# Routed window attention block followed by a convolutional selective state-space block

A Trainium2 kernel in Tile, and a series of changes to it. Each change is traced through the code, then its result is given.

`Layer0` runs, per image, a depthwise position convolution, layer norm, window-routed attention and an MLP, and stores its result in the DRAM tiles `x1`; `Layer1` reads `x1`, convolves it, scans eight-step token sequences as units of up to 256, and group-normalises into `out`. Both are Python generators, and `network` interleaves the code they emit while `need` makes `Layer0` finish the rows that a convolution reads. The tensor engine writes three PSUM pools, the vector and scalar engines read them, gpsimd multiplies SBUF tiles, and all loads and stores go through `nc.sync`. Tile accesses and slot counts order the engines, and `ActOrder` adds edges that group the scalar engine's exp, silu and gelu runs. While one unit advances through its steps, `steps` prepares the next unit's `stack` and `dbc`, and `tokens` prepares two units further on.

## The kernel

This version passes the check below.

~~~python
from contextlib import ExitStack
import numpy as np
import concourse.bass as bass
import concourse.tile as tile
from concourse import mybir
from concourse._compat import with_exitstack
F32 = mybir.dt.float32
F32R = mybir.dt.float32r
U32 = mybir.dt.uint32
AF = mybir.ActivationFunctionType
ALU = mybir.AluOpType
AX = mybir.AxisListType
PSUM = bass.MemoryType.PSUM
P = 128
H = W = 56
HW = H * W
WIN = 7
NW = WIN * WIN
WP = 64
BLK = 448
NBLK = HW // BLK
UNITS = 13
HEADS = 4
HD = 32
TOPK = 4
SCALE = P ** -0.5
LN_EPS = 1e-6
GN_EPS = 1e-5
EXP_LN = "natural_log_exp_and_others"
ST = 5
STACK = 3
PS0 = 3
PS1 = 1
LEAD = 0.6
L0_WEIGHT = 200.0
SLOTS = ((0, 0), (0, 1), (0, 3), (1, 3))
ROUNDS = ((0, 0), (0, 1), (1, -1), (1, 1), (2, 0), (3, -1), (3, 1), (4, 0))
VW = W + 4
VR = 64
VN = 8 * VW + 4
VS = 1
_PERM = np.concatenate([np.arange(0, P, 2), np.arange(1, P, 2)])
def _vectors(cols):
    return np.ascontiguousarray(np.stack(cols, axis=1))
def _depthwise(w, taps):
    own = np.arange(32)
    out = np.zeros((len(taps[0]), 32, len(taps), 4, 32), np.float32)
    for r, slots in enumerate(taps):
        for s, tap in enumerate(slots):
            if tap is not None:
                for cb in range(4):
                    out[s, own, r, cb, own] = w[32 * cb : 32 * cb + 32, tap[0], tap[1]]
    return out.reshape(-1, len(taps), 4, 32)
def _taps3():
    return [[(s, r) for s in range(3)] for r in range(3)]
def _taps5():
    seen, taps = set(), []
    for oy, ox in ROUNDS:
        taps.append([])
        for sy, sx in SLOTS:
            tap = (oy + sy, ox + sx)
            new = tap not in seen and all(0 <= v < 5 for v in tap)
            seen |= {tap} if new else set()
            taps[-1].append(tap if new else None)
    assert len(seen) == 25
    return taps
def _layer0_arrays(w):
    c = np.ascontiguousarray
    qkv = w["qkv_w"][_PERM].reshape(P, 3, P)
    vec = [w["pos_b"][_PERM], w["ln1_g"][_PERM], w["ln1_b"][_PERM], w["lepe_b"], w["wo_b"][_PERM]]
    vec += [w["ln2_g"][_PERM], w["ln2_b"][_PERM], w["mlp_b2"][_PERM]]
    vec += [*w["qkv_b"].reshape(3, P), *w["mlp_b1"].reshape(3, P)]
    return {
        "a_pos": _depthwise(w["pos_w"][_PERM][:, 0], _taps3()),
        "a_lepe": _depthwise(w["lepe_w"][:, 0], _taps5()),
        "a_qkv": c(qkv),
        "a_wo": c(w["wo_w"][:, _PERM]),
        "a_w1": c(w["mlp_w1"][_PERM].reshape(P, 3, P)),
        "a_w2": c(w["mlp_w2"][:, _PERM].reshape(3, P, P).transpose(1, 0, 2)),
        "a_vec": _vectors(vec),
    }
def _layer0_constants():
    mean = np.full((P, P), 1.0 / P, np.float32)
    centre = np.zeros((P, 3, 3), np.float32)
    centre[:, 1, 1] = 1.0
    head = np.arange(P) // HD % 2
    return {
        "k_ident": np.eye(P, dtype=np.float32),
        "k_mean": mean,
        "k_centre": np.eye(P, dtype=np.float32) - mean,
        "k_res": _depthwise(centre, _taps3()),
        "k_head": np.stack([head == 0, head == 1], axis=1).astype(np.float32),
    }
def _layer1_arrays(w):
    cw = w["conv_w"][_PERM][:, _PERM]
    conv = cw.transpose(1, 2, 3, 0).reshape(P, 9, P)
    inp = w["in_proj_w"]
    kern = w["conv1d_w"][:, 0, :]
    wx = np.zeros((8, 16, 8, 32), np.float32)
    kx = np.zeros((8, 16, 8, 32), np.float32)
    wz = np.zeros((8, 16, 8, 32), np.float32)
    for l in range(8):
        wz[l, :, l, :] = inp[32:].T
        for k in range(4):
            src = l - 3 + k
            if src >= 0:
                wx[src, :, l, :] = inp[:32].T
                kx[src, :, l, :] = kern[:, k][None, :]
    xp = w["x_proj_w"]
    wp = np.zeros((4, 32, 2, 4, 32), np.float32)
    wo = np.zeros((4, 32, 4, 16), np.float32)
    for l in range(4):
        wp[l, :, 0, l, :] = xp[0][:, None]
        wp[l, :, 1, l, :] = xp[1:].T
        wo[l, :, l, :] = w["out_proj_w"].T
    vec = [w["conv_b"][_PERM], w["gn_w"][_PERM], w["gn_b"][_PERM]]
    vec += [np.tile(w[k], 4) for k in ("conv1d_b", "dt_proj_b", "D")]
    row = np.concatenate([np.tile(w["dt_proj_w"][:, 0], 4), w["A_log"].reshape(-1)])
    c = np.ascontiguousarray
    return {
        "b_conv": c(conv),
        "b_wx": wx.reshape(P, 256),
        "b_kx": kx.reshape(P, 256),
        "b_wz": wz.reshape(P, 256),
        "b_wp": wp.reshape(P, 256),
        "b_wo": wo.reshape(P, 64),
        "b_vec": _vectors(vec),
        "b_row": c(np.broadcast_to(row, (P, row.size))),
    }
def _layer1_constants():
    group = _PERM // 32
    gmask = (group[:, None] == group[None, :]).astype(np.float32) / 32.0
    own = np.zeros((4, 32, 32, 16), np.float32)
    for d in range(32):
        own[:, d, d] = 1.0
    return {"k_ident": np.eye(P, dtype=np.float32), "k_gmask": gmask, "k_own": own.reshape(P, 512)}
def _load(nc, pool, ap, name):
    t = pool.tile(list(ap.shape), F32, tag=name, name=name)
    nc.sync.dma_start(t, ap)
    return t
class ActOrder:
    def __init__(self, tc):
        self.tc = tc
        self.set, self.first, self.run = None, None, []
    def __call__(self, name, ins):
        if name != self.set:
            first = ins
            if name == "exp":
                first = self.tc.nc.scalar.preload_act_table_set(EXP_LN)
                self._after(ins, first)
            for other in self.run:
                self._after(first, other)
            self.set, self.first, self.run = name, first, []
        else:
            self._after(ins, self.first)
        self.run.append(ins)
    def _after(self, ins, other):
        self.tc.add_manual_dep(
            ins.ins, other.ins.name,
            mybir.DependencyInfo(mybir.DependencyClass.NoSync, mybir.DependencyReason.DATA),
            reason="table sets",
        )
class Layer0:
    def __init__(self, ctx, tc, act, x, t, x1):
        self.tc, self.nc, self.act, self.x1 = tc, tc.nc, act, x1
        nc = tc.nc
        self.NB = x.shape[0]
        self.xv = x.rearrange("b (q j two) h w -> b two j q (h w)", q=2, two=2)
        cst = ctx.enter_context(tc.tile_pool(name="l0c", bufs=1))
        self.w = ctx.enter_context(tc.tile_pool(name="l0w", bufs=1))
        self.ps = ctx.enter_context(tc.tile_pool(name="l0p", bufs=PS0, space=PSUM))
        self.dram = ctx.enter_context(tc.tile_pool(name="l0d", bufs=2, space=bass.MemoryType.DRAM))
        fix = ctx.enter_context(tc.tile_pool(name="l0f", bufs=1, space=bass.MemoryType.DRAM))
        self.pos = _load(nc, cst, t["a_pos"], "pos")
        self.lep = _load(nc, cst, t["a_lepe"], "lep")
        self.wqkv = wqkv = _load(nc, cst, t["a_qkv"], "wqkv")
        self.wo = _load(nc, cst, t["a_wo"], "wo0")
        self.wm1 = wm1 = _load(nc, cst, t["a_w1"], "wm1")
        self.wm2 = _load(nc, cst, t["a_w2"], "wm2")
        vec = _load(nc, cst, t["a_vec"], "vec0")
        self.ident = _load(nc, cst, t["k_ident"], "ident0")
        self.mean = _load(nc, cst, t["k_mean"], "mean")
        self.centre = _load(nc, cst, t["k_centre"], "centre")
        head = _load(nc, cst, t["k_head"], "head")
        self.pos_b, ln1_g, ln1_b, self.lepe_b, self.wo_b, ln2_g, ln2_b, self.mlp_b2 = (
            vec[:, i : i + 1] for i in range(8)
        )
        self.bias = bias = cst.tile([P, 6], F32, tag="bias", name="bias")
        pb = self.tile_ps([P, 6], "pb")
        for i in range(6):
            w, b = (wqkv[:, i, :], ln1_b) if i < 3 else (wm1[:, i - 3, :], ln2_b)
            nc.tensor.matmul(pb[:, i : i + 1], lhsT=w, rhs=b, start=True, stop=True)
        nc.vector.tensor_add(bias, pb, vec[:, 8:14])
        nc.vector.tensor_scalar_mul(wqkv, wqkv, ln1_g)
        nc.vector.tensor_scalar_mul(wm1, wm1, ln2_g)
        self.qsb = cst.tile([P, 2, 2], F32, tag="qsb", name="qsb")
        nc.vector.tensor_scalar_mul(self.qsb[:, 0, :], head, SCALE)
        nc.vector.tensor_scalar_mul(self.qsb[:, 1, :], self.qsb[:, 0, :], bias[:, 0:1])
        self.qk64 = cst.tile([P, 2], F32, tag="qk64", name="qk64")
        nc.vector.tensor_scalar_mul(self.qk64, bias[:, 0:2], float(WP))
        self.eps = cst.tile([P, 1], F32, tag="eps0", name="eps0")
        nc.vector.memset(self.eps, LN_EPS)
        self.vd = [fix.tile([P, VR, VW], F32, tag=f"vd{k}", name=f"vd{k}") for k in range(2)]
        with tc.tile_pool(name="l0i", bufs=1) as w1:
            res = _load(nc, w1, t["k_res"], "res_k")
            nc.vector.tensor_add(self.pos, self.pos, res)
            zero = w1.tile([P, 8, VW], F32, tag="zero", name="zero")
            nc.gpsimd.memset(zero, 0.0)
            for vd in self.vd:
                for r in range(0, VR, 8):
                    nc.sync.dma_start(vd[:, r : r + 8], zero)
        self.q = cst.tile([P, WIN, 2, 2, WP], F32, tag="q", name="q")
        nc.gpsimd.memset(self.q, 0.0)
        self.mlps = []
        self.done = set()
    def tile_ps(self, shape, name):
        return self.ps.tile(shape, F32, tag="a", name=name)
    def blk(self, tag, name, bufs=2):
        return self.w.tile([P, BLK], F32, tag=tag, name=name, bufs=bufs)
    def load(self, b, i):
        xs = self.w.tile([96, 4, 8, W], F32, tag="xs", name=f"xs_{b}_{i}", bufs=1)
        for s in range(3):
            rows = slice(32 * s, 32 * s + 32)
            r0, r1 = max(0, 1 - s - 8 * i), min(8, H + 1 - s - 8 * i)
            at = (8 * i + s - 1 + r0) * W
            if r0 > 0:
                self.nc.gpsimd.memset(xs[rows, :, 0:r0], 0.0)
            if r1 < 8:
                self.nc.gpsimd.memset(xs[rows, :, r1:8], 0.0)
            for two in range(2):
                self.nc.sync.dma_start(
                    xs[rows, 2 * two : 2 * two + 2, r0:r1].rearrange("p q h w -> p q (h w)"),
                    self.xv[b, two][:, :, at : at + (r1 - r0) * W],
                )
        return xs
    def position(self, b, i, xs, xhd):
        nc = self.nc
        pp = self.tile_ps([P, 8, W], f"pp_{b}_{i}")
        for r in (1, 0, 2):
            c0, c1 = max(0, 1 - r), min(W, W + 1 - r)
            for cb in range(4):
                nc.tensor.matmul(
                    pp[32 * cb : 32 * cb + 32, :, c0:c1], lhsT=self.pos[:, r, cb, :],
                    rhs=xs[:, cb, :, c0 + r - 1 : c1 + r - 1], start=(r == 1), stop=(r == 2),
                )
        xh = self.blk("xh", f"xh_{b}_{i}")
        nc.scalar.activation(xh, pp.rearrange("p h w -> p (h w)"), AF.Identity, bias=self.pos_b)
        nc.sync.dma_start(xhd[:, i * BLK : (i + 1) * BLK], xh)
        return xh
    def normed(self, n, src, out, windows):
        nc, act = self.nc, self.act
        pc = self.tile_ps([P, BLK], f"pc0_{n}")
        nc.tensor.matmul(pc, lhsT=self.centre, rhs=src, start=True, stop=True)
        sq = self.blk("sq", f"sq_{n}", 1)
        nc.scalar.activation(sq, pc, AF.Square)
        pv = self.tile_ps([P, BLK], f"pvar_{n}")
        nc.tensor.matmul(pv, lhsT=self.mean, rhs=sq, start=True, stop=True)
        rstd = self.blk("rstd", f"rstd_{n}", 1)
        act(rstd, pv, AF.Ln, "exp", bias=self.eps)
        act(rstd, rstd, AF.Exp, "exp", scale=-0.5)
        if windows:
            by_row = "c (r w x) -> c w r x"
            nc.vector.tensor_mul(
                out.rearrange("c (w r x) -> c w r x", w=WIN, r=8),
                pc.rearrange(by_row, r=8, w=WIN),
                rstd.rearrange(by_row, r=8, w=WIN),
            )
        else:
            nc.vector.tensor_mul(out, pc, rstd)
    def project(self, b, i, y, ysum, qd, kvd, vd):
        nc = self.nc
        n = f"{b}_{i}"
        nc.vector.tensor_reduce(
            ysum[:, WIN * i : WIN * i + WIN], y.rearrange("c (w p) -> c w p", p=WP), AX.X, ALU.add
        )
        q = self.w.tile([P, WIN, 2, WP], F32, tag="qkv", name=f"q_{n}", bufs=2)
        kv = self.w.tile([P, WIN, 2, WP], F32, tag="qkv", name=f"kv_{n}", bufs=2)
        vr = self.blk("vr", f"vr_{n}", 1)
        for s in range(3):
            pq = self.tile_ps([P, BLK], f"pq_{n}_{s}")
            nc.tensor.matmul(pq, lhsT=self.wqkv[:, s, :], rhs=y, start=True, stop=True)
            src = pq.rearrange("c (w p) -> c w p", p=WP)
            if s == 0:
                for k in range(2):
                    nc.scalar.activation(
                        q[:, :, k, :], src, AF.Identity,
                        scale=self.qsb[:, 0, k : k + 1], bias=self.qsb[:, 1, k : k + 1],
                    )
            else:
                nc.vector.tensor_scalar_add(kv[:, :, s - 1, :], src, self.bias[:, s : s + 1])
            if s == 2:
                nc.scalar.activation(
                    vr.rearrange("c (r w x) -> c w r x", r=8, w=WIN),
                    pq.rearrange("c (w r x) -> c w r x", w=WIN, r=8),
                    AF.Identity, bias=self.bias[:, 2:3],
                )
            yield 1
        wins = slice(WIN * i, WIN * i + WIN)
        nc.sync.dma_start(qd[:, wins], q)
        nc.sync.dma_start(kvd[:, wins], kv)
        nc.sync.dma_start(vd[:, 8 * i + 3 : 8 * i + 11, 2 : W + 2], vr.rearrange("c (h w) -> c h w", w=W))
    def route(self, b, ysum):
        nc = self.nc
        qk = self.w.tile([P, 2, NW], F32, tag="qk", name=f"qk_{b}")
        for s in range(2):
            ps = self.tile_ps([P, NW], f"pqk_{b}_{s}")
            nc.tensor.matmul(ps, lhsT=self.wqkv[:, s, :], rhs=ysum, start=True, stop=True)
            nc.vector.tensor_scalar_add(qk[:, s, :], ps, self.qk64[:, s : s + 1])
        pl = self.tile_ps([NW, NW], f"pl_{b}")
        nc.tensor.matmul(pl, lhsT=qk[:, 0, :], rhs=qk[:, 1, :], start=True, stop=True)
        logits = self.w.tile([NW, NW], F32, tag="logits", name=f"logits_{b}")
        nc.vector.tensor_copy(logits, pl)
        top = self.w.tile([NW, 8], F32, tag="top", name=f"top_{b}")
        ix = self.w.tile([NW, 8], U32, tag="ix", name=f"ix_{b}", bufs=2)
        nc.vector.max(top, logits)
        nc.vector.max_index(ix, top, logits)
        nc.vector.tensor_scalar_min(ix, ix, NW - 1)
        return ix
    def queries(self, i, qd, k):
        for p in range(2):
            rows = slice(64 * p, 64 * p + 64)
            self.nc.sync.dma_start(self.q[rows, k, p], qd[rows, WIN * i + k.start : WIN * i + k.stop])
    def row_load(self, b, i, xhd, vd):
        nc = self.nc
        n = f"{b}_{i}"
        xh = self.blk("xh", f"xhr_{n}")
        nc.sync.dma_start(xh, xhd[:, i * BLK : (i + 1) * BLK])
        return xh, [self.shifted(b, i, 0, vd)]
    def shifted(self, b, i, half, vd):
        vs = self.w.tile([P, 4, VN], F32, tag="vs", name=f"vs_{b}_{i}_{half}", bufs=VS)
        flat = vd.rearrange("(cb j) r w -> j cb (r w)", cb=4)
        for s, (sy, sx) in enumerate(SLOTS):
            at = (8 * i + 4 * half + sy + 1) * VW + sx - 1
            self.nc.sync.dma_start(vs[32 * s : 32 * s + 32], flat[:, :, at : at + VN])
        return vs
    def lepe(self, b, i, half, vs, out):
        nc = self.nc
        pe = self.tile_ps([P, 4, W], f"ple_{b}_{i}_{half}")
        last = len(ROUNDS) - 1
        for k, (oy, ox) in enumerate(ROUNDS):
            at = oy * VW + ox + 1
            for cb in range(4):
                nc.tensor.matmul(
                    pe[32 * cb : 32 * cb + 32], lhsT=self.lep[:, k, cb, :],
                    rhs=vs[:, cb, at : at + 4 * VW].rearrange("p (h w) -> p h w", w=VW)[:, :, 0:W],
                    start=(k == 0), stop=(k == last),
                )
        cut = slice(4 * W * half, 4 * W * half + 4 * W)
        nc.scalar.activation(out[:, cut], pe.rearrange("p h w -> p (h w)"), AF.Identity, bias=self.lepe_b)
    def gather(self, n, w, kvd, ix):
        nc = self.nc
        sel = self.w.tile([P, 2, TOPK, WP], F32, tag="sel", name=f"sel_{n}", bufs=3)
        _, vs = nc.values_load_multi_w_load_instructions(
            ix[w : w + 1, 0:TOPK], engines=(mybir.EngineType.SP,), min_val=0, max_val=NW - 1,
            skip_runtime_bounds_check_because="the indices are at most 48",
        )
        for j in range(TOPK):
            nc.sync.dma_start(
                sel[:, :, j, :], kvd[:, bass.ds(vs[j], 1)].rearrange("c o s p -> c (o s) p")
            )
        return sel
    def scores(self, n, q, sel):
        nc, act = self.nc, self.act
        pv = self.tile_ps([P, 2, P], f"pvt_{n}")
        ps = self.tile_ps([P, 2, 256], f"ps_{n}")
        for p in range(2):
            nc.tensor.matmul(
                ps[:, p, :], lhsT=q[:, p].rearrange("c s p -> c (s p)"), rhs=sel[:, 0], start=True, stop=True
            )
            nc.tensor.transpose(
                pv[:, p, :], sel[:, 1, 2 * p : 2 * p + 2, :].rearrange("c j p -> c (j p)"), self.ident
            )
        v = self.w.tile([P, 2, P], F32, tag="v", name=f"v_{n}", bufs=2)
        nc.scalar.copy(v, pv)
        st = self.w.tile([P, 3, 2], F32, tag="sst", name=f"sst_{n}", bufs=2)
        nc.vector.tensor_reduce(st[:, 0, :], ps, AX.X, ALU.max, negate=True)
        e = self.w.tile([P, 2, 256], F32, tag="e", name=f"e_{n}", bufs=2)
        for p in range(2):
            act(e[:, p, :], ps[:, p, :], AF.Exp, "exp", bias=st[:, 0, p : p + 1], accum_out=st[:, 1, p : p + 1])
        nc.vector.reciprocal(st[:, 2, :], st[:, 1, :])
        for p in range(2):
            nc.scalar.activation(e[:, p, :], e[:, p, :], AF.Copy, scale=st[:, 2, p : p + 1])
        return ps, e, v
    def attend(self, n, ps, e, v, lepe, out):
        nc = self.nc
        pt = ps.rearrange("p a (h q) -> p a h q", h=2)
        for p in range(2):
            for h in range(2):
                nc.tensor.transpose(pt[:, p, h, :], e[:, p, h * P : (h + 1) * P], self.ident)
        at = self.w.tile([P, 2, 2, P], F32, tag="att", name=f"att_{n}", bufs=2)
        nc.scalar.copy(at, pt)
        po = ps[:, 0, 0:WP]
        for h in range(2):
            for head in range(HEADS):
                p, s = divmod(head, 2)
                rows = slice(HD * head, HD * head + HD)
                nc.tensor.matmul(
                    po[rows], lhsT=v[:, h, rows], rhs=at[:, p, h, s * WP : (s + 1) * WP],
                    start=(h == 0), stop=(h == 1),
                )
        nc.vector.tensor_add(out, po.rearrange("c (r x) -> c r x", r=8), lepe)
    def row_end(self, b, i, o, xh):
        nc = self.nc
        n = f"{b}_{i}"
        pw = self.tile_ps([P, BLK], f"pw_{n}")
        nc.tensor.matmul(pw, lhsT=self.wo, rhs=o, start=True, stop=True)
        x2 = self.blk("x2", f"x2_{n}", 2)
        nc.vector.scalar_tensor_tensor(x2, pw, self.wo_b, xh, ALU.add, ALU.add)
        return x2
    def mlp(self, b, i, x2, y2):
        nc = self.nc
        n = f"{b}_{i}"
        pm = None
        hid = self.w.tile([P, 3, BLK], F32, tag="hid", name=f"hid_{n}")
        for s in range(3):
            ph = self.tile_ps([P, BLK], f"ph_{n}_{s}")
            nc.tensor.matmul(ph, lhsT=self.wm1[:, s, :], rhs=y2, start=True, stop=True)
            self.act(hid[:, s, :], ph, AF.Gelu, "gelu", bias=self.bias[:, 3 + s : 4 + s])
        pm = self.tile_ps([P, BLK], f"pmlp_{n}")
        for s in range(3):
            nc.tensor.matmul(pm, lhsT=self.wm2[:, s, :], rhs=hid[:, s, :], start=(s == 0), stop=(s == 2))
        r = self.blk("r", f"r_{n}", 1)
        nc.vector.scalar_tensor_tensor(r, pm, self.mlp_b2, x2, ALU.add, ALU.add)
        nc.sync.dma_start(self.x1[b][:, i * BLK : (i + 1) * BLK], r)
        self.done.add((b, i))
    def flush(self, count=9):
        now, self.mlps = self.mlps[:count], self.mlps[count:]
        for m in now:
            self.mlp(*m)
    def image(self, b):
        w = self.w
        qd = self.dram.tile([P, NW, 2, WP], F32, tag="qd", name=f"qd_{b}")
        kvd = self.dram.tile([P, NW, 2, WP], F32, tag="kvd", name=f"kvd_{b}")
        xhd = self.dram.tile([P, HW], F32, tag="xhd", name=f"xhd_{b}")
        vd = self.vd[b % 2]
        ysum = w.tile([P, NW], F32, tag="ysum", name=f"ysum_{b}", bufs=2)
        xh = {0: self.position(b, 0, self.load(b, 0), xhd)}
        yield 2
        y = {}
        for i in range(NBLK):
            if i + 1 < NBLK:
                xh[i + 1] = self.position(b, i + 1, self.load(b, i + 1), xhd)
                yield 2.5
            y = self.blk("y", f"y1_{b}_{i}", 1)
            self.normed(f"1_{b}_{i}", xh.pop(i), y, True)
            yield 1.5
            yield from self.project(b, i, y, ysum, qd, kvd, vd)
        ix = self.route(b, ysum)
        yield 1
        rows = {0: self.row_load(b, 0, xhd, vd)}
        self.queries(0, qd, slice(0, WIN))
        sels = {}
        for k in range(2):
            sels[k] = self.gather(f"{b}_{k}", k, kvd, ix)
        yield 1
        held = None
        tail = []
        for k in range(NW):
            i, c = divmod(k, WIN)
            n = f"{b}_{k}"
            if c == 0:
                xr, vs = rows.pop(i)
                le = self.blk("lepe", f"lepe_{b}_{i}", 1)
                o = self.blk("o", f"o_{b}_{i}")
                self.lepe(b, i, 0, vs[0], le)
                yield 3.3
                self.lepe(b, i, 1, self.shifted(b, i, 1, vd), le)
                yield 3.3
            if c == 3 and i + 1 < NBLK:
                rows[i + 1] = self.row_load(b, i + 1, xhd, vd)
            if k + 2 < NW:
                sels[k + 2] = self.gather(f"{b}_{k + 2}", k + 2, kvd, ix)
            sel = sels.pop(k)
            now = self.scores(n, self.q[:, c], sel)
            if c in (3, WIN - 1) and i + 1 < NBLK:
                self.queries(i + 1, qd, slice(0, 4) if c == 3 else slice(4, WIN))
            yield 1
            if held:
                self.attend(*held)
            if tail:
                tail.pop(0)()
            yield 1
            cut = slice(8 * c, 8 * c + 8)
            held = (
                n, *now, le.rearrange("c (r x) -> c r x", r=8)[:, :, cut],
                o.rearrange("c (r x) -> c r x", r=8)[:, :, cut],
            )
            if c == WIN - 1:
                tail = self.tail(b, i, o, xr)
        self.attend(*held)
        for step in tail:
            yield 1
            step()
    def tail(self, b, i, o, xh):
        s = {}
        def first():
            s["x2"] = self.row_end(b, i, o, xh)
        def second():
            s["y2"] = self.blk("y2", f"y2_{b}_{i}", 2)
            self.normed(f"2_{b}_{i}", s["x2"], s["y2"], False)
        def third():
            self.mlps.append((b, i, s["x2"], s["y2"]))
        return [first, second, third]
    def run(self):
        for b in range(self.NB):
            yield from self.image(b)
class Unit:
    def __init__(self, b, u):
        self.b, self.u, self.n = b, u, f"{b}_{u}"
        self.T, self.S = (2, P) if u < UNITS - 1 else (1, 64)
        self.N = self.T * self.S
        self.at = 256 * u
class Layer1:
    def __init__(self, ctx, tc, act, x1, t, out, ident, need, between):
        self.tc, self.nc, self.act, self.x1 = tc, tc.nc, act, x1
        self.need, self.between, self.k = need, between, 0
        nc = tc.nc
        self.NB = out.shape[0]
        self.outv = out.rearrange("b (c two) h w -> b two c (h w)", two=2)
        cst = ctx.enter_context(tc.tile_pool(name="l1c", bufs=1))
        self.dram = ctx.enter_context(tc.tile_pool(name="l1d", bufs=2, space=bass.MemoryType.DRAM))
        self.ps_x = ctx.enter_context(tc.tile_pool(name="l1px", bufs=2, space=PSUM))
        self.ps = ctx.enter_context(tc.tile_pool(name="l1pg", bufs=PS1, space=PSUM))
        self.conv = _load(nc, cst, t["b_conv"], "conv")
        self.wx = wx = _load(nc, cst, t["b_wx"], "wx")
        self.wz = _load(nc, cst, t["b_wz"], "wz")
        wp = _load(nc, cst, t["b_wp"], "wp")
        self.wo = _load(nc, cst, t["b_wo"], "wo1")
        vec = _load(nc, cst, t["b_vec"], "vec1")
        self.ident = ident
        self.gmask = _load(nc, cst, t["k_gmask"], "gmask")
        self.conv_b, self.gn_w, self.gn_b, self.c1_b, self.dt_b, self.d_w = (
            vec[:, i : i + 1] for i in range(6)
        )
        self.amat = amat = cst.tile([P, 512], F32R, tag="amat", name="amat")
        self.wp = wp.rearrange("p (k x) -> p k x", k=2)
        with tc.tile_pool(name="l1i", bufs=1) as w1:
            kx = _load(nc, w1, t["b_kx"], "kx")
            row = _load(nc, w1, t["b_row"], "row1")
            own = _load(nc, w1, t["k_own"], "own")
            nc.vector.tensor_mul(wx, wx, kx)
            nc.vector.tensor_mul(wp[:, 0:P], wp[:, 0:P], row[:, 0:P])
            full = row[:, P:]
            act(full, full, AF.Exp, "exp")
            nc.vector.scalar_tensor_tensor(full, full, -1.0, own, ALU.mult, ALU.mult)
            high = w1.tile([P, 512], F32R, tag="ahigh", name="ahigh")
            nc.vector.tensor_copy(high, full)
            for piece in range(4):
                rows = slice(32 * piece, 32 * piece + 32)
                if piece % 2 == 0:
                    nc.vector.tensor_copy(amat[rows], full[rows])
                else:
                    nc.vector.tensor_sub(amat[rows], full[rows], high[rows].bitcast(F32))
        self.w = ctx.enter_context(tc.tile_pool(name="l1w", bufs=1))
    def tile_ps(self, shape, name):
        return self.ps.tile(shape, F32, tag="g", name=name)
    def convolve(self, b, i, yd):
        nc = self.nc
        n = f"{b}_{i}"
        self.need(b, min(i + 1, NBLK - 1))
        top, end = max(8 * i - 1, 0), min(8 * i + 9, H)
        xb = self.w.tile([P, 10, W], F32, tag="xb", name=f"xb_{n}", bufs=2)
        nc.sync.dma_start(
            xb[:, 0 : end - top], self.x1[b][:, top * W : end * W].rearrange("c (h w) -> c h w", w=W)
        )
        pc = self.tile_ps([P, 8, W], f"pc_{n}")
        taps = [4] + [k for k in range(9) if k != 4]
        for k in taps:
            dy, dx = divmod(k, 3)
            r0, r1 = max(0, 1 - dy - 8 * i), min(8, H + 1 - dy - 8 * i)
            c0, c1 = max(0, 1 - dx), min(W, W + 1 - dx)
            y0 = 8 * i + r0 + dy - 1 - top
            nc.tensor.matmul(
                pc[:, r0:r1, c0:c1],
                lhsT=self.conv[:, k, :],
                rhs=xb[:, y0 : y0 + r1 - r0, c0 + dx - 1 : c1 + dx - 1],
                start=(k == 4),
                stop=(k == taps[-1]),
            )
        yb = self.w.tile([P, BLK], F32, tag="yb", name=f"yb_{n}", bufs=1)
        nc.scalar.activation(yb, pc.rearrange("p h w -> p (h w)"), AF.Identity, bias=self.conv_b)
        nc.sync.dma_start(yd[:, i * BLK : (i + 1) * BLK], yb)
    def tokens(self, s, yd):
        nc = self.nc
        ysl = self.w.tile([P, 256], F32, tag="ysl", name=f"ysl_{s.n}", bufs=2)
        pt = self.tile_ps([P, 256], f"pt_{s.n}")
        if s.T == 2:
            nc.sync.dma_start(ysl[0:64], yd[0:64, s.at : s.at + 256])
            nc.sync.dma_start(ysl[64:P], yd[64:P, s.at + 64 : s.at + 320])
            for i in range(2):
                nc.tensor.transpose(pt[:, P * i : P * i + P], ysl[:, P * i : P * i + P], self.ident)
        else:
            nc.sync.dma_start(ysl[0:64, 0:64], yd[0:64, s.at : HW])
            nc.sync.dma_start(ysl[0:64, 64:P], yd[64:P, 0:64])
            nc.tensor.transpose(pt[:, 0:64], ysl[0:64, 0:P], self.ident[0:64, 0:64])
        seq = self.w.tile([P, 256], F32, tag="seq", name=f"seq_{s.n}", bufs=2)
        nc.scalar.copy(seq[:, 0 : s.N], pt[:, 0 : s.N])
        s.xt = self.w.tile([P, 2, 256], F32, tag="xt", name=f"xt_{s.n}", bufs=4)[:, :, 0 : s.N]
        s.zs = self.w.tile([P, 2, 256], F32, tag="zs", name=f"zs_{s.n}", bufs=4)[:, :, 0 : s.N]
        for to, w in ((s.xt, self.wx), (s.zs, self.wz)):
            px = self.tile_ps([P, 2, 256], f"px_{s.n}")[:, :, 0 : s.N]
            for h in range(2):
                nc.tensor.matmul(
                    px[:, h], lhsT=w[:, h * P : (h + 1) * P], rhs=seq[:, 0 : s.N], start=True, stop=True
                )
            if w is self.wx:
                self.act(to, px, AF.Silu, "silu", bias=self.c1_b)
            else:
                self.act(to, px, AF.Silu, "silu")
    def steps(self, s):
        nc, act = self.nc, self.act
        def tmp(tag, dtype=F32):
            self.k += 1
            return self.w.tile([P, 2, 256], dtype, tag=tag, name=f"{tag}_{s.n}_{self.k}")[:, :, 0 : s.N]
        pv = self.tile_ps([P, 2, 256], f"pv_{s.n}")[:, :, 0 : s.N]
        for h in range(2):
            nc.tensor.matmul(pv[:, h], lhsT=self.wp[:, 0], rhs=s.xt[:, h], start=True, stop=True)
        e, r, q, dt = tmp("se"), tmp("sr"), tmp("sq1"), tmp("dt")
        nc.scalar.activation(e, pv, AF.Abs, bias=self.dt_b)
        nc.scalar.activation(r, pv, AF.Relu, bias=self.dt_b)
        yield
        act(e, e, AF.Exp, "exp", scale=-1.0)
        nc.vector.tensor_scalar(q, e, 1.0, -1.0, ALU.add, ALU.add)
        act(dt, q, AF.Ln, "exp", bias=1.0)
        nc.gpsimd.tensor_add(r, r, e)
        yield
        nc.vector.tensor_sub(dt, dt, q)
        nc.vector.tensor_add(dt, dt, r)
        hi, lo = tmp("sr", F32R), tmp("sq1", F32R)
        nc.scalar.copy(hi, dt)
        nc.vector.tensor_sub(lo, dt, hi.bitcast(F32))
        parts = self.dram.tile([2, 32, 8, 256], F32, tag="parts", name=f"parts_{s.n}")
        s.stack = [
            self.w.tile([P, 4, 256], F32R, tag="stack", name=f"stack_{s.n}_{h}", bufs=STACK) for h in range(2)
        ]
        for k, part in enumerate((hi, lo)):
            for l4 in range(4):
                nc.sync.dma_start(
                    parts[k].rearrange("d (h l) n -> l d h n", h=2)[l4, :, :, 0 : s.N],
                    part[32 * l4 : 32 * l4 + 32].bitcast(F32),
                )
        for h in range(2):
            l0 = 1 - h
            for piece in range(4):
                nc.sync.dma_start(
                    s.stack[h][32 * piece : 32 * piece + 32, l0:, 0 : s.N].bitcast(F32),
                    parts[piece // 2][:, 4 * h + l0 : 4 * h + 4, 0 : s.N],
                )
        yield
        dx = tmp("se")
        nc.vector.tensor_mul(dx, dt, s.xt)
        s.dbc = self.w.tile([P, 8, s.T, 64], F32, tag="dbc", name=f"dbc_{s.n}", bufs=2)
        for i in range(s.T):
            pd = self.tile_ps([P, 2, 2, P], f"pd_{s.n}_{i}")[0 : s.S]
            cols = slice(s.S * i, s.S * i + s.S)
            for h in range(2):
                nc.tensor.transpose(pd[:, 0, h], dx[:, h, cols], self.ident)
                nc.tensor.matmul(pd[:, 1, h], lhsT=s.xt[:, h, cols], rhs=self.wp[:, 1], start=True, stop=True)
            nc.scalar.copy(
                s.dbc[0 : s.S, :, i, :].rearrange("p l (k d) -> p k l d", k=2),
                pd.rearrange("p k h (l d) -> p k (h l) d", d=32),
            )
            yield
    def column(self, s, l0, l1, kind):
        v = s.dbc[0 : s.S, l0:l1].rearrange("p l t x -> p (l t) x")
        k = (l1 - l0) * s.T
        if kind == 0:
            return v[:, :, 0:32].unsqueeze(3).to_broadcast([s.S, k, 32, 16])
        return v[:, :, 16 + 16 * kind : 32 + 16 * kind].unsqueeze(2).to_broadcast([s.S, k, 32, 16])
    def inputs(self, s, lp):
        st = self.w.tile([P, 2, s.T, 512], F32, tag="st", name=f"st_{s.n}_{lp}", bufs=ST)
        k = 2 if lp < 3 else 1
        v = st[0 : s.S, 0:k].rearrange("p l t (d s) -> p (l t) d s", s=16)
        self.nc.gpsimd.tensor_mul(v, self.column(s, 2 * lp, 2 * lp + k, 0), self.column(s, 2 * lp, 2 * lp + k, 1))
        s.st[lp] = st
    def advance(self, s, l):
        nc = self.nc
        rows = slice(0, s.S)
        px = self.ps_x.tile([P, 2, 512], F32, tag="x", name=f"pa_{s.n}_{l}")[rows, 0 : s.T]
        for i in range(s.T):
            nc.tensor.matmul(
                px[:, i], lhsT=s.stack[l // 4][:, l % 4, s.S * i : s.S * i + s.S], rhs=self.amat, start=True, stop=True
            )
        self.act(px, px, AF.Exp, "exp")
        before = s.st[(l - 1) // 2][rows, (l - 1) % 2]
        now = s.st[l // 2][rows, l % 2]
        if l < 7:
            nc.vector.tensor_mul(px, px, before)
            nc.vector.tensor_add(now, px, now)
        else:
            nc.vector.tensor_mul(now, px, before)
    def weigh(self, s, lp):
        l0 = 1 if lp == 0 else 0
        v = s.st[lp][0 : s.S, l0:2]
        v4 = v.rearrange("p l t (d s) -> p (l t) d s", s=16)
        self.nc.gpsimd.tensor_mul(v4, v4, self.column(s, 2 * lp + l0, 2 * lp + 2, 2))
        if s.ys is None:
            s.ys = self.w.tile([P, s.T, 8, 32], F32, tag="ys", name=f"ys_{s.n}", bufs=2)
        self.nc.vector.tensor_reduce(
            s.ys[0 : s.S, :, 2 * lp + l0 : 2 * lp + 2].rearrange("p t l d -> p l t d"),
            v.rearrange("p l t (d s) -> p l t d s", s=16), AX.X, ALU.add,
        )
    def ends(self, s):
        nc = self.nc
        ends = s.dbc[0 : s.S].rearrange("p l t x -> p l (t x)")[:, 0:8:7].rearrange("p l (t x) -> p l t x", t=s.T)
        dot = self.w.tile([P, 2, s.T, 16], F32, tag="dot", name=f"dot_{s.n}")[0 : s.S]
        sm = self.w.tile([P, 2, s.T], F32, tag="sm", name=f"sm_{s.n}")[0 : s.S]
        yo = self.w.tile([P, 2, s.T, 32], F32, tag="yo", name=f"yo_{s.n}")[0 : s.S]
        nc.vector.tensor_mul(dot, ends[:, :, :, 32:48], ends[:, :, :, 48:64])
        nc.vector.tensor_reduce(sm, dot, AX.X, ALU.add)
        nc.vector.tensor_mul(yo, ends[:, :, :, 0:32], sm.unsqueeze(3).to_broadcast([s.S, 2, s.T, 32]))
        ys = s.ys[0 : s.S]
        nc.scalar.copy(ys[:, :, 0], yo[:, 0])
        nc.vector.tensor_add(ys[:, :, 7], ys[:, :, 7], yo[:, 1])
    def gate(self, s):
        nc = self.nc
        py = self.tile_ps([P, 2, 256], f"py_{s.n}")[:, :, 0 : s.N]
        for i in range(s.T):
            for h in range(2):
                nc.tensor.transpose(
                    py[:, h, s.S * i : s.S * i + s.S],
                    s.ys[0 : s.S, i, 4 * h : 4 * h + 4].rearrange("p l d -> p (l d)"),
                    self.ident[0 : s.S, 0 : s.S],
                )
        nc.vector.scalar_tensor_tensor(py, s.xt, self.d_w, py, ALU.mult, ALU.add)
        s.ym = self.w.tile([P, 2, 256], F32, tag="ym", name=f"ym_{s.n}", bufs=1)[:, :, 0 : s.N]
        nc.vector.tensor_mul(s.ym, py, s.zs)
    def output(self, s, xrd, stats):
        nc = self.nc
        po = self.tile_ps([P, 256], f"po_{s.n}")
        if s.T == 2:
            for i in range(2):
                for h in range(2):
                    c = P * i + 64 * h
                    nc.tensor.matmul(
                        po[:, c : c + 64], lhsT=s.ym[:, h, P * i : P * i + P], rhs=self.wo, start=True, stop=True
                    )
        else:
            for h in range(2):
                nc.tensor.matmul(
                    po[64 * h : 64 * h + 64, 0:64], lhsT=s.ym[:, h], rhs=self.wo, start=True, stop=True
                )
        n = 256 if s.T == 2 else 64
        xo = self.w.tile([P, 256], F32, tag="xo", name=f"xo_{s.n}", bufs=2)[:, 0:n]
        nc.scalar.copy(xo, po[:, 0:n])
        nc.vector.bn_stats(stats[:, s.u, :], xo)
        nc.sync.dma_start(xrd[:, s.at : s.at + n], xo)
    def moments(self, b, stats):
        nc, act = self.nc, self.act
        mv = self.w.tile([P, 2], F32, tag="mv", name=f"mv_{b}")
        nc.vector.bn_aggr(mv, stats)
        pm = self.tile_ps([P, 2], f"pm_{b}")
        nc.tensor.matmul(pm[:, 0:1], lhsT=self.gmask, rhs=mv[:, 0:1], start=True, stop=True)
        gst = self.w.tile([P, 6], F32, tag="gst", name=f"gst_{b}", bufs=2)
        nc.vector.tensor_copy(gst[:, 0:1], pm[:, 0:1])
        nc.vector.tensor_sub(gst[:, 1:2], mv[:, 0:1], gst[:, 0:1])
        nc.vector.tensor_mul(gst[:, 1:2], gst[:, 1:2], gst[:, 1:2])
        nc.vector.tensor_add(gst[:, 1:2], gst[:, 1:2], mv[:, 1:2])
        pv = self.tile_ps([P, 2], f"pvr_{b}")
        nc.tensor.matmul(pv[:, 0:1], lhsT=self.gmask, rhs=gst[:, 1:2], start=True, stop=True)
        v, r, u = gst[:, 2:3], gst[:, 3:4], gst[:, 1:2]
        nc.vector.tensor_scalar_add(v, pv[:, 0:1], GN_EPS)
        act(r, v, AF.Ln, "exp")
        act(r, r, AF.Exp, "exp", scale=-0.5)
        nc.vector.tensor_mul(u, v, r)
        nc.vector.tensor_mul(u, u, r)
        nc.vector.tensor_scalar(u, u, -0.5, 1.5, ALU.mult, ALU.add)
        nc.vector.tensor_mul(r, r, u)
        nc.vector.tensor_mul(gst[:, 4:5], gst[:, 3:4], self.gn_w)
        nc.vector.tensor_mul(gst[:, 5:6], gst[:, 0:1], gst[:, 4:5])
        nc.vector.tensor_sub(gst[:, 5:6], self.gn_b, gst[:, 5:6])
        return gst
    def normalise(self, b, xrd, gst):
        nc = self.nc
        for i in range(NBLK):
            blk = slice(i * BLK, (i + 1) * BLK)
            lo, hi = i * BLK + 64, min((i + 1) * BLK + 64, HW)
            xn = self.w.tile([P, BLK], F32, tag="xn", name=f"xn_{b}_{i}", bufs=2)
            nc.sync.dma_start(xn, xrd[:, blk])
            res = self.w.tile([P, BLK], F32, tag="res", name=f"res_{b}_{i}", bufs=1)
            nc.sync.dma_start(res[0:64], self.x1[b][0:64, blk])
            nc.sync.dma_start(res[64:P, 0 : hi - lo], self.x1[b][64:P, lo:hi])
            if hi - lo < BLK:
                nc.sync.dma_start(res[64:P, hi - lo : BLK], self.x1[b][64:P, 0:64])
            self.act(xn, xn, AF.Silu, "silu", bias=gst[:, 5:6], scale=gst[:, 4:5])
            nc.gpsimd.tensor_add(xn, xn, res)
            nc.sync.dma_start(self.outv[b, 0][:, blk], xn[0:64])
            nc.sync.dma_start(self.outv[b, 1][:, lo:hi], xn[64:P, 0 : hi - lo])
            if hi - lo < BLK:
                nc.sync.dma_start(self.outv[b, 1][:, 0:64], xn[64:P, hi - lo : BLK])
    def run(self):
        units = [Unit(b, u) for b in range(self.NB) for u in range(UNITS)]
        yd, rows, xrd, stats, ready = {}, {}, {}, {}, []
        def tokens(at):
            for s in units[at : at + 2]:
                if s.b not in yd:
                    yd[s.b] = self.dram.tile([P, HW], F32, tag="yd", name=f"yd_{s.b}")
                    rows[s.b] = 0
                upto = NBLK if s.T == 1 else min(NBLK, -(-(s.at + 320) // BLK))
                while rows[s.b] < upto:
                    self.convolve(s.b, rows[s.b], yd[s.b])
                    rows[s.b] += 1
                    yield
            for s in units[at : at + 2]:
                self.tokens(s, yd[s.b])
                yield
            while ready:
                self.normalise(*ready.pop(0))
            self.between()
        def all_of(gen):
            for _ in gen:
                pass
        all_of(tokens(0))
        all_of(self.steps(units[0]))
        units[0].st, units[0].ys = {}, None
        for lp in range(2):
            self.inputs(units[0], lp)
        for at, s in enumerate(units):
            nxt = units[at + 1] if at + 1 < len(units) else None
            prev = units[at - 1] if at else None
            if s.u == 0:
                xrd[s.b] = self.dram.tile([P, HW], F32, tag="xrd", name=f"xrd_{s.b}")
                stats[s.b] = self.w.tile([P, UNITS, 6], F32, tag="stats", name=f"stats_{s.b}", bufs=2)
            todo = self.steps(nxt) if nxt else iter(())
            ahead = tokens(at + 2) if at % 2 == 0 and at + 2 < len(units) else iter(())
            for l in range(1, 8):
                if l in (1, 2):
                    self.inputs(s, l + 1)
                self.advance(s, l)
                yield 1
                if l % 2 == 0:
                    self.weigh(s, l // 2 - 1)
                if prev:
                    if l == 1:
                        self.ends(prev)
                    if l == 2:
                        self.gate(prev)
                    if l == 3:
                        self.output(prev, xrd[prev.b], stats[prev.b])
                    if l == 4 and prev.u == UNITS - 1:
                        ready.append((prev.b, xrd[prev.b], self.moments(prev.b, stats[prev.b])))
                next(todo, None)
                if l >= 4:
                    next(ahead, None)
                if nxt and l >= 6:
                    if l == 6:
                        all_of(todo)
                        nxt.st, nxt.ys = {}, None
                    self.inputs(nxt, l - 6)
            all_of(ahead)
            self.weigh(s, 3)
        self.ends(s)
        self.gate(s)
        self.output(s, xrd[s.b], stats[s.b])
        self.normalise(s.b, xrd[s.b], self.moments(s.b, stats[s.b]))
@with_exitstack
def network(ctx: ExitStack, tc: tile.TileContext, t, out):
    nc = tc.nc
    NB = out.shape[0]
    order = ActOrder(tc)
    def act(out, in_, func, table, **kw):
        order(table, nc.scalar.activation(out, in_, func, **kw))
    dram = ctx.enter_context(tc.tile_pool(name="dram", bufs=1, space=bass.MemoryType.DRAM))
    x1 = [dram.tile([P, HW], F32, tag=f"x1_{b}", name=f"x1_{b}") for b in range(NB)]
    l0 = Layer0(ctx, tc, act, t["x"], t, x1)
    first = l0.run()
    def need(b, i):
        while (b, i) not in l0.done:
            if l0.mlps:
                l0.flush(1)
            elif next(first, None) is None:
                l0.flush()
    l1 = Layer1(ctx, tc, act, x1, t, out, l0.ident, need, lambda: l0.flush(2))
    second = l1.run()
    done0 = done1 = 0.0
    while True:
        if done0 < done1 + LEAD:
            w = next(first, None)
            if w is None:
                done0 = float("inf")
            else:
                done0 += w / L0_WEIGHT
        else:
            if next(second, None) is None:
                break
            done1 += 1.0 / (7 * UNITS)
def kernel(**inputs):
    import concourse.bacc as bacc
    from concourse.bass_utils import run_bass_kernel_spmd
    x = np.ascontiguousarray(inputs["x"])
    layer = [
        {k[8:]: np.asarray(v) for k, v in inputs.items() if k.startswith(f"L{i}_conv_")} for i in range(2)
    ]
    arrays = {
        "x": x,
        **_layer0_arrays(layer[0]),
        **_layer1_arrays(layer[1]),
        **_layer0_constants(),
        **_layer1_constants(),
    }
    nc = bacc.Bacc("TRN2", target_bir_lowering=False, num_devices=1)
    t = {}
    for name, a in arrays.items():
        t[name] = nc.dram_tensor(name, a.shape, mybir.dt.from_np(a.dtype), kind="ExternalInput").ap()
    out = nc.dram_tensor("out", x.shape, F32, kind="ExternalOutput").ap()
    with tile.TileContext(nc) as tc:
        network(tc, t, out)
    r = run_bass_kernel_spmd(nc, [arrays], core_ids=[0])
    return r.results[0]["out"]
~~~

## The check

Each version is built for the chip and then run in the instruction-level simulator with its race detector on. The run must end, and the outputs must be finite and agree with the reference within bounds. A version can fail by a data race (a PSUM bank conflict among them), a semaphore race, a deadlock, NaN or inf, wrong values, a read of memory that it has not written, or a refusal by the build. The simulator fills memory that was never written with NaN and refuses most reads of bytes that still belong to an earlier tile. Tile gives a tile its slot at its first write; tiles of one tag take their slots in the order in which the code first writes them, while other ready work may be reordered; a deadlock over slots is found when the kernel is built.

## Change 1, to the kernel above

~~~diff
--- before.py
+++ after.py
@@ -30,7 +30,7 @@
 ST = 5
 STACK = 3
 PS0 = 3
-PS1 = 1
+PS1 = 2
 LEAD = 0.6
 L0_WEIGHT = 200.0
 SLOTS = ((0, 0), (0, 1), (0, 3), (1, 3))
@@ -618,12 +618,10 @@
         e, r, q, dt = tmp("se"), tmp("sr"), tmp("sq1"), tmp("dt")
         nc.scalar.activation(e, pv, AF.Abs, bias=self.dt_b)
         nc.scalar.activation(r, pv, AF.Relu, bias=self.dt_b)
-        yield
         act(e, e, AF.Exp, "exp", scale=-1.0)
         nc.vector.tensor_scalar(q, e, 1.0, -1.0, ALU.add, ALU.add)
         act(dt, q, AF.Ln, "exp", bias=1.0)
         nc.gpsimd.tensor_add(r, r, e)
-        yield
         nc.vector.tensor_sub(dt, dt, q)
         nc.vector.tensor_add(dt, dt, r)
         hi, lo = tmp("sr", F32R), tmp("sq1", F32R)
@@ -646,9 +644,9 @@
                     s.stack[h][32 * piece : 32 * piece + 32, l0:, 0 : s.N].bitcast(F32),
                     parts[piece // 2][:, 4 * h + l0 : 4 * h + 4, 0 : s.N],
                 )
-        yield
         dx = tmp("se")
         nc.vector.tensor_mul(dx, dt, s.xt)
+        yield
         s.dbc = self.w.tile([P, 8, s.T, 64], F32, tag="dbc", name=f"dbc_{s.n}", bufs=2)
         for i in range(s.T):
             pd = self.tile_ps([P, 2, 2, P], f"pd_{s.n}_{i}")[0 : s.S]
@@ -660,7 +658,6 @@
                 s.dbc[0 : s.S, :, i, :].rearrange("p l (k d) -> p k l d", k=2),
                 pd.rearrange("p k h (l d) -> p k (h l) d", d=32),
             )
-            yield
     def column(self, s, l0, l1, kind):
         v = s.dbc[0 : s.S, l0:l1].rearrange("p l t x -> p (l t) x")
         k = (l1 - l0) * s.T
@@ -828,25 +825,26 @@
                     self.inputs(s, l + 1)
                 self.advance(s, l)
                 yield 1
+                if l == 1:
+                    next(todo, None)
+                    if prev:
+                        self.ends(prev)
+                if l == 2 and prev:
+                    self.gate(prev)
                 if l % 2 == 0:
                     self.weigh(s, l // 2 - 1)
-                if prev:
-                    if l == 1:
-                        self.ends(prev)
-                    if l == 2:
-                        self.gate(prev)
-                    if l == 3:
+                if l == 3:
+                    if prev:
                         self.output(prev, xrd[prev.b], stats[prev.b])
-                    if l == 4 and prev.u == UNITS - 1:
-                        ready.append((prev.b, xrd[prev.b], self.moments(prev.b, stats[prev.b])))
-                next(todo, None)
+                    all_of(todo)
+                    if nxt:
+                        nxt.st, nxt.ys = {}, None
+                if l == 4 and prev and prev.u == UNITS - 1:
+                    ready.append((prev.b, xrd[prev.b], self.moments(prev.b, stats[prev.b])))
+                if nxt and l in (4, 6):
+                    self.inputs(nxt, (l - 4) // 2)
                 if l >= 4:
                     next(ahead, None)
-                if nxt and l >= 6:
-                    if l == 6:
-                        all_of(todo)
-                        nxt.st, nxt.ys = {}, None
-                    self.inputs(nxt, l - 6)
             all_of(ahead)
             self.weigh(s, 3)
         self.ends(s)
~~~

The change raises PS1 to 2, packs steps into two stretches run at l == 1 and l == 3, and moves inputs(nxt, ...) to l == 4 and l == 6. Two things are to be checked: whether the PSUM pools l0p, l1px and l1pg together fit in the eight banks, and whether the next unit's second stack tile can wait for advance(s, 3) without a deadlock.

The largest tile of tag `a`, `[P, 2, 256]` in float32, is 2048 bytes, so `l0p` with `PS0 = 3` takes 3 banks. `l1px` has `bufs=2` and tiles `[P, 2, 512]` of 4096 bytes, 2 banks per slot and 4 in all. The largest tile of tag `g`, `[P, 2, 2, P]`, is 2048 bytes, so `l1pg` with `PS1 = 2` asks for 2 banks. All three pools enter `ctx` and stay open together. The Trainium skill's PSUM page gives 8 banks of 2 KiB per partition. After 3 + 4 only 1 is left where `l1pg` asks for 2; the sum is 9.

Both stack tiles of the next unit are written in the stretch at `l == 1`. With `STACK = 3` the second needs the slot of `s.stack[0]`, last read in `advance(s, 3)`. `advance(s, 2)` and `advance(s, 3)` read only `self.amat` and tiles of `s`, so that wait closes no circle.

The bank sum decides: `l1pg` has no room and the kernel cannot be built.

Verdict: the build refuses it.

Result: the version was refused by the build.

~~~text
ValueError: Not enough space for pool "l1pg" with 4 kb per partition, max_allocated=0 in MemoryType.PSUM. There was 1 banks left
  Pool allocated at kernel.py:523
  line 905, in kernel: network(tc, t, out)
~~~

## Change 2, to the kernel above

~~~diff
--- before.py
+++ after.py
@@ -618,12 +618,10 @@
         e, r, q, dt = tmp("se"), tmp("sr"), tmp("sq1"), tmp("dt")
         nc.scalar.activation(e, pv, AF.Abs, bias=self.dt_b)
         nc.scalar.activation(r, pv, AF.Relu, bias=self.dt_b)
-        yield
         act(e, e, AF.Exp, "exp", scale=-1.0)
         nc.vector.tensor_scalar(q, e, 1.0, -1.0, ALU.add, ALU.add)
         act(dt, q, AF.Ln, "exp", bias=1.0)
         nc.gpsimd.tensor_add(r, r, e)
-        yield
         nc.vector.tensor_sub(dt, dt, q)
         nc.vector.tensor_add(dt, dt, r)
         hi, lo = tmp("sr", F32R), tmp("sq1", F32R)
@@ -646,9 +644,9 @@
                     s.stack[h][32 * piece : 32 * piece + 32, l0:, 0 : s.N].bitcast(F32),
                     parts[piece // 2][:, 4 * h + l0 : 4 * h + 4, 0 : s.N],
                 )
-        yield
         dx = tmp("se")
         nc.vector.tensor_mul(dx, dt, s.xt)
+        yield
         s.dbc = self.w.tile([P, 8, s.T, 64], F32, tag="dbc", name=f"dbc_{s.n}", bufs=2)
         for i in range(s.T):
             pd = self.tile_ps([P, 2, 2, P], f"pd_{s.n}_{i}")[0 : s.S]
@@ -660,7 +658,6 @@
                 s.dbc[0 : s.S, :, i, :].rearrange("p l (k d) -> p k l d", k=2),
                 pd.rearrange("p k h (l d) -> p k (h l) d", d=32),
             )
-            yield
     def column(self, s, l0, l1, kind):
         v = s.dbc[0 : s.S, l0:l1].rearrange("p l t x -> p (l t) x")
         k = (l1 - l0) * s.T
@@ -828,25 +825,26 @@
                     self.inputs(s, l + 1)
                 self.advance(s, l)
                 yield 1
+                if l == 1:
+                    next(todo, None)
+                    if prev:
+                        self.ends(prev)
+                if l == 2 and prev:
+                    self.gate(prev)
                 if l % 2 == 0:
                     self.weigh(s, l // 2 - 1)
-                if prev:
-                    if l == 1:
-                        self.ends(prev)
-                    if l == 2:
-                        self.gate(prev)
-                    if l == 3:
+                if l == 3:
+                    if prev:
                         self.output(prev, xrd[prev.b], stats[prev.b])
-                    if l == 4 and prev.u == UNITS - 1:
-                        ready.append((prev.b, xrd[prev.b], self.moments(prev.b, stats[prev.b])))
-                next(todo, None)
+                    all_of(todo)
+                    if nxt:
+                        nxt.st, nxt.ys = {}, None
+                if l == 4 and prev and prev.u == UNITS - 1:
+                    ready.append((prev.b, xrd[prev.b], self.moments(prev.b, stats[prev.b])))
+                if nxt and l in (4, 6):
+                    self.inputs(nxt, (l - 4) // 2)
                 if l >= 4:
                     next(ahead, None)
-                if nxt and l >= 6:
-                    if l == 6:
-                        all_of(todo)
-                        nxt.st, nxt.ys = {}, None
-                    self.inputs(nxt, l - 6)
             all_of(ahead)
             self.weigh(s, 3)
         self.ends(s)
~~~

The change packs steps into two stretches, run at l == 1 and l == 3, and moves inputs(nxt, ...) to l == 4 and l == 6. Two things are to be checked: whether the next unit's stack writes, coded before advance(s, 2), get slots among three without a deadlock, and whether five st slots suffice when inputs(nxt, 0) comes at l == 4.

`next(todo, None)` at `l == 1` runs `steps(nxt)` to the yield after `dx`, so both of its stack tiles are written there. Of three slots `s` holds two. The first new tile takes the third, last read at l = 7 of the previous unit. The second needs the slot of `s.stack[0]`, read at l = 1, 2 and 3 through `s.stack[l // 4]`. Those calls read only `self.amat` and tiles of `s`, and `act` ties their exps only to `self.first`, since silu and gelu are coded from `l >= 4` on. The four DMAs wait one way for `advance(s, 3)`, which waits for none of them.

A unit writes four `st` tiles, so with `ST = 5` each needs the fifth one before it released. `inputs(nxt, 0)` needs `st[3]` of the previous unit, weighed at that unit's end. `inputs(nxt, 1)` needs `s.st[0]`, weighed at l = 2. `nxt.st[2]` and `nxt.st[3]` need `s.st[1]` and `s.st[2]`, weighed at l = 4 and 6. Every release precedes its write, and `all_of(todo)` at `l == 3` has filled `nxt.dbc`.

Verdict: it passes the check.

Result: the version passed the check.

## Change 3, to the kernel above

~~~diff
--- before.py
+++ after.py
@@ -30,6 +30,7 @@
 ST = 5
 STACK = 3
 PS0 = 3
+AHEAD = 30
 PS1 = 1
 LEAD = 0.6
 L0_WEIGHT = 200.0
@@ -623,7 +624,6 @@
         nc.vector.tensor_scalar(q, e, 1.0, -1.0, ALU.add, ALU.add)
         act(dt, q, AF.Ln, "exp", bias=1.0)
         nc.gpsimd.tensor_add(r, r, e)
-        yield
         nc.vector.tensor_sub(dt, dt, q)
         nc.vector.tensor_add(dt, dt, r)
         hi, lo = tmp("sr", F32R), tmp("sq1", F32R)
@@ -660,7 +660,6 @@
                 s.dbc[0 : s.S, :, i, :].rearrange("p l (k d) -> p k l d", k=2),
                 pd.rearrange("p k h (l d) -> p k (h l) d", d=32),
             )
-            yield
     def column(self, s, l0, l1, kind):
         v = s.dbc[0 : s.S, l0:l1].rearrange("p l t x -> p (l t) x")
         k = (l1 - l0) * s.T
@@ -903,7 +902,7 @@
     for name, a in arrays.items():
         t[name] = nc.dram_tensor(name, a.shape, mybir.dt.from_np(a.dtype), kind="ExternalInput").ap()
     out = nc.dram_tensor("out", x.shape, F32, kind="ExternalOutput").ap()
-    with tile.TileContext(nc) as tc:
+    with tile.TileContext(nc, schedule_with_timeline_sim=True) as tc:
         network(tc, t, out)
     r = run_bass_kernel_spmd(nc, [arrays], core_ids=[0])
     return r.results[0]["out"]
~~~

The change removes two yields from steps, adds an unused constant AHEAD and has TileContext schedule with schedule_with_timeline_sim=True. Two things are to be checked: whether the next unit's second stack tile, now coded before advance(s, 3), gets its slot without a deadlock under that scheduler, and whether the pd tiles, written without a yield between them, share the single slot of l1pg in order.

Two yields remain in `steps`: one after the Relu and one after the stack DMAs. The call at l = 2 therefore writes both stack tiles of `nxt`, after `advance(s, 2)`. With `STACK = 3` the second needs the slot of `s.stack[0]`, whose last readers are the matmuls of `advance(s, 3)`. These need `self.amat`, `s.stack[0]` and a `px` slot, which `advance(s, 1)` frees, and none of that comes from `nxt`. The next tile of tag `stack` belongs to a later unit, so the waiting DMAs hold back no first write that `advance(s, 3)` needs. The wait runs one way, so whatever order the scheduler picks among ready work, `advance(s, 3)` becomes ready and frees the slot.

The call at l = 3 writes `pd` for i = 0 and i = 1. Each is 2048 bytes, the one bank of `l1pg`. Its two transposes and two matmuls are read by one `nc.scalar.copy` into `nxt.dbc`, coded before the next `pd`. That copy needs only `pd` and a `dbc` slot, which `ends(prev)` released at l = 1. The second `pd` waits for the first copy, and the copy for nothing later.

Verdict: it passes the check.

Result: the version passed the check.

## Change 4, on top of change 2

~~~diff
--- before.py
+++ after.py
@@ -30,6 +30,7 @@
 ST = 5
 STACK = 3
 PS0 = 3
+AHEAD = 300
 PS1 = 1
 LEAD = 0.6
 L0_WEIGHT = 200.0
@@ -622,6 +623,7 @@
         nc.vector.tensor_scalar(q, e, 1.0, -1.0, ALU.add, ALU.add)
         act(dt, q, AF.Ln, "exp", bias=1.0)
         nc.gpsimd.tensor_add(r, r, e)
+        yield
         nc.vector.tensor_sub(dt, dt, q)
         nc.vector.tensor_add(dt, dt, r)
         hi, lo = tmp("sr", F32R), tmp("sq1", F32R)
@@ -671,6 +673,9 @@
         self.nc.gpsimd.tensor_mul(v, self.column(s, 2 * lp, 2 * lp + k, 0), self.column(s, 2 * lp, 2 * lp + k, 1))
         s.st[lp] = st
     def advance(self, s, l):
+        with self.tc.high_priority(offset=AHEAD):
+            self._advance(s, l)
+    def _advance(self, s, l):
         nc = self.nc
         rows = slice(0, s.S)
         px = self.ps_x.tile([P, 2, 512], F32, tag="x", name=f"pa_{s.n}_{l}")[rows, 0 : s.T]
@@ -901,7 +906,7 @@
     for name, a in arrays.items():
         t[name] = nc.dram_tensor(name, a.shape, mybir.dt.from_np(a.dtype), kind="ExternalInput").ap()
     out = nc.dram_tensor("out", x.shape, F32, kind="ExternalOutput").ap()
-    with tile.TileContext(nc) as tc:
+    with tile.TileContext(nc, schedule_with_timeline_sim=True) as tc:
         network(tc, t, out)
     r = run_bass_kernel_spmd(nc, [arrays], core_ids=[0])
     return r.results[0]["out"]
~~~

The change restores one yield in steps, wraps advance in high_priority(offset=AHEAD) with AHEAD at 300, and turns on schedule_with_timeline_sim. Two things are to be checked: whether the raised instructions of advance still follow the writes of stack and st and the order set by ActOrder, and whether all_of(todo) at l == 3 completes stack and dbc before inputs(nxt, 0) and the next unit's advance.

`_advance` first-writes only tag `x`, and raising it reorders no tag, since tiles of one tag take their slots in the order in which the code first writes them. Its matmuls read `s.stack[l // 4]`, written by DMAs, and its vector instructions read and update `s.st`, first written in `inputs`. Each access is an edge, and a priority ranks only instructions whose edges are met. `weigh` multiplies a state tile in place and keeps its edge behind the `advance` that reads it. `order` ties each exp to `self.first`, and the first silu or gelu after them to every member of `self.run`.

With the yield after `nc.gpsimd.tensor_add(r, r, e)`, l = 1 runs through that add, and `all_of(todo)` at `l == 3` runs the rest after `advance(s, 3)`. The slot of `s.stack[0]`, which the second new stack tile needs, is released by earlier code. `s.stack[0]` is loaded from `l0` = 1, and `advance` reads its columns 1 to 3 only. The same call fills `nxt.dbc`, in the slot that `ends(prev)` released at l = 1. `inputs(nxt, 0)` comes at l = 4, and `advance` of `nxt` in its own pass, so both read written tiles.

Verdict: it passes the check.

Result: the version passed the check.

## Change 5, on top of change 4

~~~diff
--- before.py
+++ after.py
@@ -30,7 +30,7 @@
 ST = 5
 STACK = 3
 PS0 = 3
-AHEAD = 300
+AHEAD = 0
 PS1 = 1
 LEAD = 0.6
 L0_WEIGHT = 200.0
@@ -623,7 +623,6 @@
         nc.vector.tensor_scalar(q, e, 1.0, -1.0, ALU.add, ALU.add)
         act(dt, q, AF.Ln, "exp", bias=1.0)
         nc.gpsimd.tensor_add(r, r, e)
-        yield
         nc.vector.tensor_sub(dt, dt, q)
         nc.vector.tensor_add(dt, dt, r)
         hi, lo = tmp("sr", F32R), tmp("sq1", F32R)
~~~

The change sets AHEAD to 0, so advance runs under high_priority(offset=0), and removes the yield after the gpsimd add in steps. Two things are to be checked: whether the next unit's second stack tile, now coded at l == 1, can wait for advance(s, 3) without a deadlock, and whether the scheduler still places advance in a satisfiable order at that offset.

One yield is left in `steps`, after `dx`, so `next(todo, None)` at `l == 1` writes both stack tiles of `nxt`. Three slots hold `s.stack[0]`, `s.stack[1]` and the first new tile. The second waits until the matmuls of l = 1, 2 and 3 on `s.stack[0]` are done. Those of `advance(s, 2)` and `advance(s, 3)` read `s.stack[0]` and `self.amat`, both already written. The rest of that stretch, the multiply into `dx`, reads `dt` and `nxt.xt`, no stack tile. Nothing that leads to `advance(s, 3)` waits for the four DMAs, so the circle stays open.

`high_priority(offset=AHEAD)` wraps the call and leaves the body of `_advance` as it was. Its edges come from tile accesses and `order`. Step l reads the state that step l - 1 wrote, which fixes the sequence. Tag `x` has two slots: a third `px` needs the first, whose last reader is the last vector instruction of its own step, coded earlier. An offset of 0 neither adds nor removes an edge, so `advance` has a satisfiable order.

Verdict: it passes the check.

Result: the version passed the check.

## Change 6, on top of change 4

~~~diff
--- before.py
+++ after.py
@@ -30,7 +30,7 @@
 ST = 5
 STACK = 3
 PS0 = 3
-AHEAD = 300
+AHEAD = 30
 PS1 = 1
 LEAD = 0.6
 L0_WEIGHT = 200.0
@@ -623,7 +623,6 @@
         nc.vector.tensor_scalar(q, e, 1.0, -1.0, ALU.add, ALU.add)
         act(dt, q, AF.Ln, "exp", bias=1.0)
         nc.gpsimd.tensor_add(r, r, e)
-        yield
         nc.vector.tensor_sub(dt, dt, q)
         nc.vector.tensor_add(dt, dt, r)
         hi, lo = tmp("sr", F32R), tmp("sq1", F32R)
@@ -772,27 +771,29 @@
         nc.vector.tensor_mul(gst[:, 5:6], gst[:, 0:1], gst[:, 4:5])
         nc.vector.tensor_sub(gst[:, 5:6], self.gn_b, gst[:, 5:6])
         return gst
-    def normalise(self, b, xrd, gst):
-        nc = self.nc
-        for i in range(NBLK):
-            blk = slice(i * BLK, (i + 1) * BLK)
-            lo, hi = i * BLK + 64, min((i + 1) * BLK + 64, HW)
-            xn = self.w.tile([P, BLK], F32, tag="xn", name=f"xn_{b}_{i}", bufs=2)
-            nc.sync.dma_start(xn, xrd[:, blk])
-            res = self.w.tile([P, BLK], F32, tag="res", name=f"res_{b}_{i}", bufs=1)
-            nc.sync.dma_start(res[0:64], self.x1[b][0:64, blk])
-            nc.sync.dma_start(res[64:P, 0 : hi - lo], self.x1[b][64:P, lo:hi])
-            if hi - lo < BLK:
-                nc.sync.dma_start(res[64:P, hi - lo : BLK], self.x1[b][64:P, 0:64])
-            self.act(xn, xn, AF.Silu, "silu", bias=gst[:, 5:6], scale=gst[:, 4:5])
-            nc.gpsimd.tensor_add(xn, xn, res)
-            nc.sync.dma_start(self.outv[b, 0][:, blk], xn[0:64])
-            nc.sync.dma_start(self.outv[b, 1][:, lo:hi], xn[64:P, 0 : hi - lo])
-            if hi - lo < BLK:
-                nc.sync.dma_start(self.outv[b, 1][:, 0:64], xn[64:P, hi - lo : BLK])
+    def fetch(self, b, i, xrd, gst):
+        nc = self.nc
+        blk = slice(i * BLK, (i + 1) * BLK)
+        lo, hi = i * BLK + 64, min((i + 1) * BLK + 64, HW)
+        xn = self.w.tile([P, BLK], F32, tag="xn", name=f"xn_{b}_{i}", bufs=2)
+        nc.sync.dma_start(xn, xrd[:, blk])
+        res = self.w.tile([P, BLK], F32, tag="res", name=f"res_{b}_{i}", bufs=2)
+        nc.sync.dma_start(res[0:64], self.x1[b][0:64, blk])
+        nc.sync.dma_start(res[64:P, 0 : hi - lo], self.x1[b][64:P, lo:hi])
+        if hi - lo < BLK:
+            nc.sync.dma_start(res[64:P, hi - lo : BLK], self.x1[b][64:P, 0:64])
+        return b, blk, lo, hi, xn, res, gst
+    def normalise(self, b, blk, lo, hi, xn, res, gst):
+        nc = self.nc
+        self.act(xn, xn, AF.Silu, "silu", bias=gst[:, 5:6], scale=gst[:, 4:5])
+        nc.gpsimd.tensor_add(xn, xn, res)
+        nc.sync.dma_start(self.outv[b, 0][:, blk], xn[0:64])
+        nc.sync.dma_start(self.outv[b, 1][:, lo:hi], xn[64:P, 0 : hi - lo])
+        if hi - lo < BLK:
+            nc.sync.dma_start(self.outv[b, 1][:, 0:64], xn[64:P, hi - lo : BLK])
     def run(self):
         units = [Unit(b, u) for b in range(self.NB) for u in range(UNITS)]
-        yd, rows, xrd, stats, ready = {}, {}, {}, {}, []
+        yd, rows, xrd, stats, ready, fetched = {}, {}, {}, {}, [], []
         def tokens(at):
             for s in units[at : at + 2]:
                 if s.b not in yd:
@@ -806,9 +807,11 @@
             for s in units[at : at + 2]:
                 self.tokens(s, yd[s.b])
                 yield
-            while ready:
-                self.normalise(*ready.pop(0))
+            for f in fetched:
+                self.normalise(*f)
             self.between()
+            fetched[:] = [self.fetch(*r) for r in ready[:2]]
+            del ready[:2]
         def all_of(gen):
             for _ in gen:
                 pass
@@ -845,7 +848,8 @@
                     if nxt:
                         nxt.st, nxt.ys = {}, None
                 if l == 4 and prev and prev.u == UNITS - 1:
-                    ready.append((prev.b, xrd[prev.b], self.moments(prev.b, stats[prev.b])))
+                    gst = self.moments(prev.b, stats[prev.b])
+                    ready += [(prev.b, i, xrd[prev.b], gst) for i in range(NBLK)]
                 if nxt and l in (4, 6):
                     self.inputs(nxt, (l - 4) // 2)
                 if l >= 4:
@@ -855,7 +859,12 @@
         self.ends(s)
         self.gate(s)
         self.output(s, xrd[s.b], stats[s.b])
-        self.normalise(s.b, xrd[s.b], self.moments(s.b, stats[s.b]))
+        gst = self.moments(s.b, stats[s.b])
+        ready += [(s.b, i, xrd[s.b], gst) for i in range(NBLK)]
+        for f in fetched:
+            self.normalise(*f)
+        for r in ready:
+            self.normalise(*self.fetch(*r))
 @with_exitstack
 def network(ctx: ExitStack, tc: tile.TileContext, t, out):
     nc = tc.nc
~~~

The change sets AHEAD to 30, removes a yield from steps, splits normalise into fetch and normalise spread over tokens calls, and gives res two buffers. Two things are to be checked: whether every block is fetched and normalised once while its xn, res and gst slots are still held, and whether the SBUF pools still fit with the second res buffer.

`ready` gets 7 entries per image, as `NBLK` is 3136 / 448. Each `tokens` pass normalises what `fetched` holds, then fetches `ready[:2]` and deletes those two; the end of `run` drains both lists. Each block is fetched and normalised once, and two `xn` and two `res` slots hold a fetched pair. `gst` has two slots, reused two images later. At least six `tokens` passes lie between, and seven blocks take five. The first place holds.

Per partition, tiles padded to 32 bytes, `l0c` takes 19680 bytes, `l0w` 70176 and `l1c` 10528, together 100384; `l0i` and `l1i` are closed. `l1w` holds `st` 40960, `xt` and `zs` 16384, `stack` 12288, `dbc` 8192, the four `tmp` tags 8192, and other tags 23680. `res` with `bufs=2` adds 2 × 1792 = 3584, which makes 113280. The Trainium skill's SBUF page leaves 224 − 16 = 208 KiB, 212992 bytes. The sum of these tiles is 213664, at least 672 too many. `l1w` is opened last and finds no room, so the build refuses it.

Verdict: the build refuses it.

Result: the version was refused by the build.

~~~text
ValueError: Not enough space for pool "l1w" with 110.625 kb per partition, max_allocated=0 in MemoryType.SB. There was 109.8125 kb per partition left
  Pool allocated at kernel.py:555
  line 919, in kernel: network(tc, t, out)
~~~
